# A change to a kernel

A Trainium2 kernel in Tile. Each change is traced through the code before it is run; then its result is given, and at the end why.

## The inputs

The reference program's inputs, by name, type and shape:

~~~text
x: float32 [16, 192, 64, 64]
L0_conv_ln1_w: float32 [192]
L0_conv_ln1_b: float32 [192]
L0_conv_in_proj_w: float32 [384, 192]
L0_conv_in_proj_b: float32 [384]
L0_conv_dw_k: float32 [192, 1, 3, 3]
L0_conv_le_k: float32 [192, 1, 3, 3]
L0_conv_decay_logits: float32 [4, 192]
L0_conv_mix_logits: float32 [4, 192]
L0_conv_input_scale: float32 [4, 192]
L0_conv_bn_w: float32 [192]
L0_conv_bn_b: float32 [192]
L0_conv_out_proj_w: float32 [192, 192]
L0_conv_out_proj_b: float32 [192]
L0_conv_ln2_w: float32 [192]
L0_conv_ln2_b: float32 [192]
L0_conv_fc1_w: float32 [768, 192]
L0_conv_fc1_b: float32 [768]
L0_conv_fc2_w: float32 [192, 768]
L0_conv_fc2_b: float32 [192]
L1_conv_w1: float32 [48, 192]
L1_conv_gamma: float32 [48]
L1_conv_beta: float32 [48]
L1_conv_running_mean: float32 [48]
L1_conv_running_var: float32 [48]
L1_conv_w2: float32 [1728, 48]
L1_conv_b2: float32 [1728]
L1_conv_bias: float32 [192]
~~~

## The kernel

This version passes the check below. Parts that the changes do not touch are left out, as marked.

~~~python
from contextlib import ExitStack
import concourse.bass as bass
import concourse.tile as tile
from concourse import mybir
from concourse.masks import make_identity
from concourse._compat import with_exitstack
F32 = mybir.dt.float32
AF = mybir.ActivationFunctionType
ALU = mybir.AluOpType
AX = mybir.AxisListType
PSUM = bass.MemoryType.PSUM
C = 192
HW = 64
NPIX = HW * HW
RW = HW + 2
CH = 512
CR = CH // HW
NCH = NPIX // CH
GR = 2 * CR
NG = HW // GR
NFC = 6
RED = 48
NTAP = 4
GC = 8
NCG = C // GC
BR = 16
NB = HW // BR
AR = CR // 2
PARTS = ((1, 6), (6, 12), (12, 18), (18, NCG))
(LN1W, LN1B, INB, GTB, DW, LE, DEC, MIX, ISC, BNW, BNB, OUTB, LN2W, LN2B, FC2B, BIAS, B2) = (
    0, 1, 2, 3, 4, 13, 22, 26, 30, 34, 35, 36, 37, 38, 39, 40, 41)
NPRM = 50
@with_exitstack
def conv_block_kernel(ctx: ExitStack, tc: tile.TileContext, x, prm, w_in, w_out, w_fc1, b_fc1, w_fc2, w1, bn1, w2, out):
    nc = tc.nc
    n_img_all = x.shape[0]
    n_pairs = n_img_all // 2
    n_half = n_img_all // 2
    xv = x.rearrange("b c h w -> b c (h w)")
    ov = out.rearrange("b c h w -> b c (h w)")
    HALF = (slice(0, 64), slice(64, 128))
    ORDER = {mybir.EngineType.PE, mybir.EngineType.DVE, mybir.EngineType.Activation, mybir.EngineType.SP,
             mybir.EngineType.Pool}
    def stt(o, in0, scalar, in1, **kw):
        nc.vector.scalar_tensor_tensor(o, in0, scalar, in1, ALU.mult, ALU.add, **kw)
    def load_cls3(dst, src):
        v = src.rearrange("(t p) n -> p t n", p=64)
        nc.sync.dma_start(dst[0:64], v)
        nc.sync.dma_start(dst[64:128], v)
    cp = ctx.enter_context(tc.tile_pool(name="const", bufs=1))
    dram = ctx.enter_context(tc.tile_pool(name="dram", bufs=1, space=bass.MemoryType.DRAM))
    GE = 2 * GC * BR
    pg_d = [dram.tile([n_half, NB, 2 * HW, (hi - lo) * GE], F32, tag=f"pg_d{i}", name=f"pg_d{i}")
            for i, (lo, hi) in enumerate(PARTS)]
    mixed_d = dram.tile([n_half, NB, 2 * HW, NCG, GC * BR], F32, tag="mixed_d", name="mixed_d")
    dv_d = dram.tile([NCG, 3, 128, GC], F32, tag="dv_d", name="dv_d")
    lv_d = dram.tile([NCG, 2, 5, 128, GC // 2], F32, tag="lv_d", name="lv_d")
    pt3 = cp.tile([128, 3, NPRM], F32, tag="pt3", name="pt3")
    eps5 = cp.tile([128, 1], F32, tag="eps5", name="eps5")
    eps6 = cp.tile([128, 1], F32, tag="eps6", name="eps6")
    k2 = ctx.enter_context(tc.tile_pool(name="k2", bufs=1))
    wo = k2.tile([128, C], F32, tag="wo", name="wo")
    wo2 = k2.tile([128, 3, 128], F32, tag="wo2", name="wo2")
    wf1 = k2.tile([128, 3, NFC * 128], F32, tag="wf1", name="wf1")
    wf2 = k2.tile([128, NFC, C], F32, tag="wf2", name="wf2")
    bf1 = k2.tile([128, NFC], F32, tag="bf1", name="bf1")
    w1t = k2.tile([128, 3, RED], F32, tag="w1t", name="w1t")
    w2t = k2.tile([RED, NTAP, C], F32, tag="w2t", name="w2t")
    b1 = k2.tile([RED, 4], F32, tag="b1", name="b1")
    s1 = k2.tile([RED, 1], F32, tag="s1", name="s1")
    pv = k2.tile([128, 2, NPRM], F32, tag="pv", name="pv")
    mean_bd = k2.tile([128, 128], F32, tag="mean_bd", name="mean_bd")
    def load_weights(k):
        if k == 0:
            for q in HALF:
                nc.gpsimd.memset(mean_bd[q, q], 1.0 / C)
            nc.sync.dma_start(wo, w_out[0:128])
            for q in HALF:
                nc.sync.dma_start(wo2[q, :, q], w_out[128:C].rearrange("k (t m) -> k t m", m=64))
        elif k == 1:
            load_cls3(wf1, w_fc1)
        elif k == 2:
            nc.sync.dma_start(wf2, w_fc2.rearrange("(m p) c -> p m c", p=128))
        elif k == 3:
            nc.sync.dma_start(bf1, b_fc1)
            load_cls3(w1t, w1)
            nc.sync.dma_start(w2t, w2[:, 0:NTAP, :])
# ... lines 88 to 92 left out
    def finish_weights(k, pb):
        if k == 0:
            nc.scalar.activation(s1, b1[:, 3:4], AF.Sqrt, bias=eps5[0:RED])
            nc.vector.reciprocal(s1, s1)
            nc.vector.tensor_mul(s1, s1, b1[:, 0:1])
            for m in range(NFC):
                for t in range(3):
                    nc.tensor.matmul(pb[:, m:m + 1], wf1[0:64, t, 128 * m:128 * m + 128],
                                     pt3[0:64, t, LN2B:LN2B + 1], start=(t == 0), stop=(t == 2))
            nc.vector.tensor_add(bf1, bf1, pb[:, 0:NFC])
        else:
            nc.vector.tensor_scalar_mul(wf1[:, k - 1], wf1[:, k - 1], pt3[:, k - 1, LN2W:LN2W + 1])
    n_blk = n_half * NB
    NPG = n_blk * GE
    lowp = ctx.enter_context(tc.tile_pool(name="low", bufs=1))
    low = lowp.tile([128, NPG + 5 * HW * (GC // 2)], F32, tag="low", name="low")
    pg_even = low[:, 0:NPG].rearrange("p (n k c j) -> p n k c j", k=2, c=GC, j=BR)
    lm_even = low[:, NPG:].rearrange("p (k m c) -> p k m c", k=5, m=HW)
    tiles3 = lambda a: a.rearrange("p (t n) -> p t n", t=3)
    y_low = low[:, 0:6 * CH].rearrange("p (t w e) -> p t w e", t=3, w=2)
    x2s = [tiles3(low[:, (6 + 3 * i) * CH:(9 + 3 * i) * CH]) for i in range(2)]
    mxs = [tiles3(low[:, (12 + 3 * i) * CH:(15 + 3 * i) * CH]) for i in range(2)]
    early = ExitStack()
    ce = early.enter_context(tc.tile_pool(name="early", bufs=1))
    ident = ce.tile([128, 128], F32, tag="ident", name="ident")
    ones = ce.tile([128, 128], F32, tag="ones", name="ones")
    bias_g = ce.tile([128, C], F32, tag="bias_g", name="bias_g")
    dec_b = ce.tile([128, 2, C // 2], F32, tag="dec_b", name="dec_b")
    bias_q = ce.tile([128, 3, C // 2], F32, tag="bias_q", name="bias_q")
    stats = ce.tile([128, C, 6], F32, tag="stats", name="stats")
    mask = ce.tile([128, 2, 1, HW], F32, tag="mask", name="mask")
    dev = ce.tile([128, 2, C], F32, tag="dev", name="dev")
    mats = [{"dm": ce.tile([128, 3, HW, GC], F32, tag=f"dm{i}", name=f"dm{i}")} for i in range(2)]
    mats[0]["lm"] = lm_even
    bn_sc = cp.tile([128, 2], F32, tag="bn_sc", name="bn_sc")
    bn_bi = cp.tile([128, 2], F32, tag="bn_bi", name="bn_bi")
    mv = cp.tile([128, 2, 2], F32, tag="mv", name="mv")
    def load_dm(g):
        for i, q in enumerate(HALF):
            v = dv_d[g, :, 0:1, :]
            src = bass.AP(v.tensor, v.offset, [[GC, HW], [128 * GC, 3], [1, HW * GC]])
            (nc.sync, nc.gpsimd)[i].dma_start(mats[g % 2]["dm"][q].rearrange("p k m c -> p k (m c)"), src)
    def load_lm(g):
        n = GC // 2
        for i, q in enumerate(HALF):
            v = lv_d[g, i, :, 0:1, :]
            src = bass.AP(v.tensor, v.offset, [[n, HW], [128 * n, 5], [1, HW * n]])
            (nc.sync, nc.gpsimd)[i].dma_start(mats[g % 2]["lm"][q].rearrange("p k m c -> p k (m c)"), src)
    def load_x2(n):
        p, c = divmod(n, NCH)
        lo, hi = c * CH, (c + 1) * CH
        for i, q in enumerate(HALF):
            nc.sync.dma_start(x2s[n % 2][q], xv[2 * p + i, :, lo:hi].rearrange("(t p) n -> p t n", p=64))
    def load_y(n, y, queue, ts=(0, 1, 2)):
        p, c = divmod(n, NCH)
        for t, q, i, c0 in ((0, slice(0, 128), 0, 0), (1, slice(0, 128), 1, 0), (2, HALF[0], 0, 128), (2, HALF[1], 1, 128)):
            if t in ts:
                nq = (q.stop - q.start) // 32
                ih, i8 = divmod(2 * p + i, n_half)
                v = mixed_d[i8, c // 2, HALF[ih]].rearrange("w g e -> w (g e)")[:, c0 * BR:(c0 + 32 * nq) * BR]
                for wh in range(2):
                    queue.dma_start(y[q, t, wh], v[32 * wh:32 * wh + 32].rearrange("w (q e) -> q w e", q=nq))
    with ExitStack() as stage:
        ka = stage.enter_context(tc.tile_pool(name="ka", bufs=1))
        wi = ka.tile([128, 3, NCG, 2, GC], F32, tag="wi", name="wi")
        lo = slice(0, 64)
        w0 = wf2.rearrange("p m c -> p (m c)").rearrange("p (t n) -> p t n", t=3)
        room = wf1.rearrange("p t m -> p (t m)")
        cut = lambda p, at_, n: room[0:p, at_:at_ + n]
        dg = cut(64, 768, 576).rearrange("p (t k n) -> p t k n", t=3, k=3)
        lnb = cut(64, 1344, 384).rearrange("p (t n) -> p t n", t=3)
        mean_w = cut(64, 0, 128)
        dcol, imp = cut(64, 1728, 64), cut(64, 1792, 64)
        indt, svt = cut(3, 1984, 128), cut(3, 2112, C)
        dec = ka.tile([64, 3, 4], F32, tag="dec", name="dec")
        gain = ka.tile([64, 3, 4], F32, tag="gain", name="gain")
        tmp = ka.tile([64, 3, 4], F32, tag="tmp", name="tmp")
        red = ka.tile([64, 3], F32, tag="red", name="red")
        bp = ka.tile([64, 3], F32, tag="bp", name="bp")
        sv = ka.tile([64, 3, 3, 3], F32, tag="sv", name="sv")
        ind = ka.tile([128, 3], F32, tag="ind", name="ind")
        gts = {}
        def bank():
            return psa.tile([128, CH], F32, tag="pb", name="pb")
        def projection_weights():
            by_group = lambda v: v.rearrange("p (k g c) -> p g k c", k=2, c=GC)
            flat = lambda v: v.rearrange("p g k c -> p (g k c)")
            for t in range(3):
                nc.vector.tensor_scalar_mul(wi[:, t], by_group(w0[:, t]), pt3[:, t, LN1W:LN1W + 1])
            pc = bank()
            for t in range(3):
                nc.tensor.matmul(pc[:, 0:2 * C], mean_w, flat(wi[lo, t]), start=(t == 0), stop=(t == 2))
            return lambda: [nc.vector.tensor_sub(flat(wi[:, t]), flat(wi[:, t]), pc[:, 0:2 * C]) for t in range(3)]
        def decays():
            nc.scalar.activation(dec, pt3[lo, :, DEC:DEC + 4], AF.Sigmoid)
            nc.vector.tensor_scalar(dec, dec, 0.05, 0.995, ALU.max, ALU.min)
            nc.scalar.activation(tmp, pt3[lo, :, ISC:ISC + 4], AF.Tanh)
            nc.vector.tensor_scalar_add(tmp, tmp, 1.0)
            nc.vector.tensor_reduce(red, pt3[lo, :, MIX:MIX + 4], AX.X, ALU.max)
            for t in range(3):
                nc.vector.tensor_scalar(gain[:, t], pt3[lo, t, MIX:MIX + 4], red[:, t:t + 1], None, ALU.subtract)
            nc.scalar.activation(gain, gain, AF.Exp)
        def gains():
            nc.vector.tensor_reduce(red, gain, AX.X, ALU.add)
            nc.vector.reciprocal(red, red)
            nc.vector.tensor_mul(gain, gain, tmp)
            nc.vector.tensor_scalar(tmp, dec, -1.0, 1.0, ALU.mult, ALU.add)
            nc.vector.tensor_mul(gain, gain, tmp)
            for t in range(3):
                nc.vector.tensor_scalar_mul(gain[:, t], gain[:, t], red[:, t:t + 1])
        def diagonals(t):
            for k, v in enumerate((pt3[lo, t, GTB:GTB + 1], dec[:, t, 2:3], dec[:, t, 3:4])):
                nc.vector.tensor_scalar_mul(dg[:, t, k], ident[lo, lo], v)
            nc.vector.tensor_scalar_mul(lnb[:, t], ones[lo], pt3[lo, t, LN1B:LN1B + 1])
        def gate_bias():
            pb = bank()
            for t in range(3):
                nc.tensor.matmul(pb[:, 0:C], lnb[:, t], w0[lo, t, C:2 * C], start=(t == 0), stop=False)
            for t in range(3):
                nc.tensor.matmul(pb[:, 64 * t:64 * t + 64], ones[lo], dg[:, t, 0], start=False, stop=(t == 2))
            nc.vector.tensor_copy(bias_g, pb[:, 0:C])
        def by_half(dst, src):
            for i, q in enumerate(HALF):
                nc.vector.tensor_copy(dst[q].rearrange("p (g c) -> p g c", c=GC // 2),
                                      src[q].rearrange("p (g i c) -> p g i c", i=2, c=GC // 2)[:, :, i])
        def decay_rows():
            pd = bank()[:, 0:2 * C].rearrange("p (k c) -> p k c", k=2)
            for t in range(3):
                for k in range(2):
                    nc.tensor.matmul(pd[:, k, 64 * t:64 * t + 64], ones[lo], dg[:, t, 1 + k],
                                     start=(t == 0 and k == 0), stop=(t == 2 and k == 1))
            for k in range(2):
                by_half(dec_b[:, k], pd[:, k])
        def projection_bias():
            pbp = bank()
            for t in range(3):
                for u in range(3):
                    nc.tensor.matmul(pbp[lo, t:t + 1], w0[lo, u, 64 * t:64 * t + 64], pt3[lo, u, LN1B:LN1B + 1],
                                     start=(u == 0), stop=(u == 2))
            nc.vector.tensor_add(bp, pbp[lo, 0:3], pt3[lo, :, INB])
            nc.vector.memset(ind, 1.0)
            nc.vector.tensor_add(ind[:, 1:2], ident[:, 63:64], ident[:, 127:128])
            nc.vector.tensor_add(ind[:, 2:3], ident[:, 0:1], ident[:, 64:65])
        def tap_sums(t):
            taps9 = pt3[lo, t, DW:DW + 9].rearrange("p (i j) -> p j i", j=3)
            for k, rr in enumerate((slice(0, 3), slice(1, 3), slice(0, 2))):
                nc.vector.tensor_reduce(sv[:, t, k, 1:3], taps9[:, 0::2, rr], AX.X, ALU.add)
                nc.vector.tensor_reduce(sv[:, t, k, 0:1], taps9[:, 1:2, rr], AX.X, ALU.add)
                nc.vector.tensor_add(sv[:, t, k, 0:1], sv[:, t, k, 0:1], sv[:, t, k, 1:2])
                nc.vector.tensor_add(sv[:, t, k, 0:1], sv[:, t, k, 0:1], sv[:, t, k, 2:3])
            nc.vector.tensor_scalar_mul(sv[:, t], sv[:, t], bp[:, t:t + 1])
            nc.vector.tensor_scalar_mul(sv[:, t, :, 1:3], sv[:, t, :, 1:3], -1.0)
        def columns():
            pi = bank()
            nc.tensor.transpose(pi[0:3, 0:128], ind, ident)
            nc.vector.tensor_copy(indt, pi[0:3, 0:128])
        def sums_across(k):
            pr = bank()
            for t in range(3):
                nc.tensor.transpose(pr[0:3, 64 * t:64 * t + 64], sv[:, t, k], ident[lo, lo])
            nc.vector.tensor_copy(svt, pr[0:3, 0:C])
        def conv_bias(k):
            pq = bank()
            nc.tensor.matmul(pq[:, 0:C], indt, svt, start=True, stop=True)
            by_half(bias_q[:, k], pq[:, 0:C])
        slot = lambda k: cut(64, 384 * (k % 2), 384).rearrange("p (t n) -> p t n", t=3)
        def vector(k):
            gv = slot(k)
            nc.vector.memset(gv, 0.0)
            if k < 3:
                nc.vector.tensor_copy(gv[:, :, 62:65], pt3[lo, :, DW + 3 * k:DW + 3 * k + 3])
            elif k < 6:
                le = pt3[lo, :, LE + 3 * (k - 3):LE + 3 * (k - 3) + 3]
                nc.vector.tensor_copy(gv[:, :, 62:65], le[:, :, ::-1])
            else:
                nc.vector.tensor_copy(gv[:, :, 63:64], gain[:, :, k - 4:k - 3])
        def runs(t):
            gv = slot(4)
            if t == 0:
                nc.vector.memset(imp, 0.0)
            for k, vec in ((0, gv[:, t, 63:127]), (1, gv[:, t, 63::-1])):
                run = cut(64, 1856 + 64 * k, 64)
                nc.vector.tensor_scalar_mul(dcol, ones[lo, 0:64], dec[:, t, k:k + 1])
                nc.vector.tensor_copy(imp[:, 0:1], gain[:, t, k:k + 1])
                nc.vector.tensor_tensor_scan(run, dcol, imp, 0.0, ALU.mult, ALU.add)
                nc.vector.tensor_add(vec, vec, run)
        def positions(k):
            pg = bank()
            for t in range(3):
                nc.tensor.transpose(pg[:, 64 * t:64 * t + 64], slot(k)[:, t], ident[lo, lo])
            gts[k] = ka.tile([128, C], F32, tag="gt", name="gt", bufs=2)
            nc.scalar.copy(gts[k], pg[:, 0:C])
        def store_vector(k, part):
            queue = (nc.sync, nc.gpsimd)[part % 2]
            if k < 3:
                n = NCG // 2
                queue.dma_start(dv_d[part * n:part * n + n, k].rearrange("g s c -> s g c"),
                                  gts[k].rearrange("s (g c) -> s g c", c=GC)[:, part * n:part * n + n])
            else:
                n = NCG // 4
                queue.dma_start(lv_d[part * n:part * n + n, :, k - 3].rearrange("g i s c -> s (g i) c"),
                                  gts[k].rearrange("s (g c) -> s g c", c=GC // 2)[:, 2 * part * n:2 * part * n + 2 * n])
        side = {}
        def beside(n, f, *args):
            side.setdefault(n, []).append((f, args))
# ... lines 298 to 307 left out
        for k in range(3):
            beside(11 + 2 * k, sums_across, k)
            beside(12 + 2 * k, conv_bias, k)
        for k, n in enumerate((9, 11, 13, 15, 19, 24, 28, 32)):
            beside(n, vector, k)
            if k == 4:
                for t in range(3):
                    beside(n + 1 + t, runs, t)
            end = n + (5 if k == 4 else 2)
            beside(end, positions, k)
            for part in range(2 if k < 3 else 4):
                beside(end + 1 + part, store_vector, k, part)
        for k in range(5):
# ... lines 321 to 323 left out
        beside(48, load_dm, 1)
        beside(50, lambda: finish_weights(0, bank()))
        for k in range(3):
            beside(51 + k, finish_weights, k + 1, None)
        xp = stage.enter_context(tc.tile_pool(name="xa", bufs=4))
        sp = stage.enter_context(tc.tile_pool(name="sa", bufs=2))
        stg = stage.enter_context(tc.tile_pool(name="stg", bufs=2))
        psa = stage.enter_context(tc.tile_pool(name="psa", bufs=1, space=PSUM))
        n_ac = n_pairs * NCH
        per = BR // AR
        xr = x.rearrange("b (t p) (j u r) w -> b u p t j (r w)", p=64, u=2, r=2)
        ast = [dict() for _ in range(n_ac)]
        stag = {}
        def load_a(n):
            blk, part = divmod(n, per)
            p, u = divmod(blk, 2)
            xa = xp.tile([128, 3, CH], F32, tag="xa", name="xa")
            for i, q in enumerate(HALF):
                for t in range(3):
                    (nc.sync, nc.gpsimd)[i].dma_start(
                        xa[q, t].rearrange("p (g n) -> p g n", n=128), xr[2 * p + i, u, :, t, part * AR:(part + 1) * AR])
            ast[n]["xa"] = xa
        def pixels(n, t, g):
            return ast[n]["xa"][:, t, g * 128:(g + 1) * 128]
        def turn(n):
            xt = psa.tile([128, 3, AR, 128], F32, tag="xt", name="ps_xt")
            for t in range(3):
                for g in range(AR):
                    nc.tensor.transpose(xt[:, t, g], pixels(n, t, g), ident)
            ast[n].update(xt=xt, st6=sp.tile([128, AR, 2, 6], F32, tag="st6", name="st6"),
                          mv=sp.tile([128, AR, 2, 2], F32, tag="mva", name="mva"))
        def variance(n, g):
            s = ast[n]
            for i, q in enumerate(HALF):
                nc.vector.bn_stats(s["st6"][:, g, i], s["xt"][:, :, g, q])
                nc.vector.bn_aggr(s["mv"][:, g, i], s["st6"][:, g, i])
        def deviation(n):
            rs = sp.tile([128, AR, 2], F32, tag="rsa", name="rsa")
            nc.scalar.activation(rs, ast[n]["mv"][:, :, :, 1], AF.Sqrt, bias=eps6)
            nc.vector.reciprocal(rs, rs)
            ast[n]["rs"] = rs
        def project(n):
            blk, part = divmod(n, per)
            if part == 0:
                both_i = stg.tile([128, 2, 2 * C, BR], F32, tag="stg", name="stg")
                stag[blk] = [both_i[:, i] for i in range(2)]
            for g in range(AR):
                ps = [psa.tile([128, 2 * C], F32, tag=f"pj{i}", name=f"ps_pj{i}", bufs=2) for i in range(2)]
                for t in range(3):
                    for i, q in enumerate(HALF):
                        nc.tensor.matmul(ps[i], pixels(n, t, g)[q], wi[q, t].rearrange("p g k c -> p (g k c)"),
                                         start=(t == 0), stop=(t == 2))
                if n + 1 < n_ac:
                    variance(n + 1, g)
                j, rs = part * AR + g, ast[n]["rs"]
                nc.vector.tensor_scalar_mul(stag[blk][0][:, :, j], ps[0], rs[:, g, 0:1])
                nc.scalar.activation(stag[blk][1][:, :, j], ps[1], AF.Copy, scale=rs[:, g, 1:2])
        def each(blk):
            p, u = divmod(blk, 2)
            for i in range(2):
                ih, i8 = divmod(2 * p + i, n_half)
                for par, q in enumerate(HALF):
                    yield i, par, q, i8, 2 * u + par, HALF[ih]
        def store_first(blk):
            for i, par, q, i8, b, qh in each(blk):
                (nc.gpsimd, nc.sync)[par].dma_start(pg_even[qh, i8 * NB + b].rearrange("p k c j -> p (k c j)"),
                                                    stag[blk][i][q, 0:2 * GC].rearrange("p o j -> p (o j)"))
        def store(blk, d, queues):
            lo_, hi_ = PARTS[d]
            for i, par, q, i8, b, qh in each(blk):
                queues[par].dma_start(pg_d[d][i8, b, qh],
                                      stag[blk][i][q, lo_ * 2 * GC:hi_ * 2 * GC].rearrange("p o j -> p (o j)"))
        with tc.manual_schedule(engines=ORDER):
# ... lines 397 to 418 left out
            for n in range(n_ac):
                if n + 3 < n_ac:
                    load_a(n + 3)
                blk, part = divmod(n, per)
                if blk:
                    if part == 0:
                        store_first(blk - 1)
                    store(blk - 1, part, (nc.gpsimd, nc.sync))
                    if part == per - 1:
                        stag.pop(blk - 1)
                if n + 1 < n_ac:
                    turn(n + 1)
# ... lines 431 to 433 left out
                for f, args in side.pop(n, ()):
                    f(*args)
            store_first(blk)
            store(blk, 0, (nc.gpsimd, nc.sync))
            for d in range(1, len(PARTS)):
                store(blk, d, (nc.gpsimd, nc.gpsimd))
    with ExitStack() as stage:
        pg_odd = []
        kb = stage.enter_context(tc.tile_pool(name="kb", bufs=1))
        pg_odd.append(kb.tile([128, n_blk, 2, GC, BR], F32, tag="pg_o0", name="pg_o0"))
        wb = stage.enter_context(tc.tile_pool(name="wb", bufs=2))
        kc = stage.enter_context(tc.tile_pool(name="kc", bufs=1))
        psb = stage.enter_context(tc.tile_pool(name="psb", bufs=2, space=PSUM))
        n_bp = C // 2
        hp_ = GC // 2
        grp = [dict() for _ in range(NCG)]
        bst = [dict() for _ in range(n_bp)]
        def load_pg(g):
            s = grp[g]
            if g == 2:
                pg_odd.append(kc.tile([128, n_blk, 2, GC, BR], F32, tag="pg_o1", name="pg_o1"))
            s["pg"] = pg_even if g % 3 == 0 else pg_odd[g % 3 - 1]
            if g:
                d = [lo_ <= g < hi_ for lo_, hi_ in PARTS].index(True)
                lo_ = (g - PARTS[d][0]) * GE
                nc.sync.dma_start(s["pg"].rearrange("p n k c j -> p n (k c j)"),
                                  pg_d[d][:, :, :, lo_:lo_ + GE].rearrange("i b p e -> p (i b) e"))
        def depthwise(k):
            g, c = divmod(k, hp_)
            s = grp[g]
            ps = psb.tile([128, 2, CH], F32, tag="d", name="ps_d", bufs=2)
            def part(di, src, dst, stop=False):
                for ih, q in enumerate(HALF):
                    for i, o in enumerate(HALF):
                        ch = c + hp_ * i
                        nc.tensor.matmul(dst(ps[o, ih]), mats[g % 2]["dm"][q, di + 1, :, ch], src(s["pg"][q, :, 0, ch]),
                                         start=(di == 0), stop=stop)
            blocks = lambda a: a.rearrange("p (i b) j -> p i b j", b=NB)
# ... lines 472 to 477 left out
            q = wb.tile([128, 2, CH], F32, tag="q", name="q", bufs=3)
# ... lines 479 to 483 left out
        def tables(k):
            bst[k]["tab"] = []
            for d in range(2):
                tab = wb.tile([128, 2 * CH], F32, tag=f"tab{d}", name=f"tab{d}")
                nc.scalar.activation(tab.rearrange("p (n h) -> p n h", h=HW), mask[:, d].broadcast_to([128, n_img_all, HW]),
                                     AF.Copy, scale=dec_b[:, d, k:k + 1])
                bst[k]["tab"].append(tab)
        def scans(k):
            q = bst[k]["q"].rearrange("p i n -> p (i n)")
            bst[k]["v"] = []
            for d in range(2):
                tab = bst[k]["tab"][d]
                v = wb.tile([128, 2, CH], F32, tag=f"v{d}", name=f"v{d}")
                vf = v.rearrange("p i n -> p (i n)")
                if d == 0:
                    nc.vector.tensor_tensor_scan(vf, tab, q, 0.0, ALU.mult, ALU.add)
                else:
                    nc.vector.tensor_tensor_scan(vf[:, ::-1], tab[:, ::-1], q[:, ::-1], 0.0, ALU.mult, ALU.add)
                bst[k]["v"].append(v)
        def lmul(k, m, src, dst, start, stop):
            g, c = divmod(k, hp_)
            for i, q in enumerate(HALF):
                for ih, o in enumerate(HALF):
                    nc.tensor.matmul(dst(bst[k]["ps"][i][o]), mats[g % 2]["lm"][q, m, :, c], src(q, ih), start=start, stop=stop)
        def local(k):
            bst[k]["ps"] = [psb.tile([128, CH], F32, tag="l", name="ps_l", bufs=4) for _ in range(2)]
            img = lambda a: a.rearrange("p (n h) -> p n h", h=HW)
            q = bst[k]["q"]
            lmul(k, 1, lambda h, ih: q[h, ih], lambda a: a, True, False)
            lmul(k, 0, lambda h, ih: img(q[h, ih])[:, :, 0:HW - 1], lambda a: img(a)[:, :, 1:HW], False, False)
            lmul(k, 2, lambda h, ih: img(q[h, ih])[:, :, 1:HW], lambda a: img(a)[:, :, 0:HW - 1], False, False)
        def vertical(k):
            for d in range(2):
                lmul(k, 3 + d, lambda h, ih: bst[k]["v"][d][h, ih], lambda a: a, False, d == 1)
        def sigmoid(k):
            g, c = divmod(k, hp_)
            bst[k]["sg"] = []
            for i in range(2):
                ch = c + hp_ * i
                n = g * GC + ch
                sg = wb.tile([128, CH], F32, tag="sg", name="sg", bufs=4)
                nc.scalar.activation(sg.rearrange("p (i j b) -> p i j b", b=NB, j=BR),
                                     grp[g]["pg"][:, :, 1, ch].rearrange("p (i b) j -> p i j b", b=NB),
                                     AF.Sigmoid, bias=bias_g[:, n:n + 1])
                bst[k]["sg"].append(sg)
        def gate(k):
            g, c = divmod(k, hp_)
            s = grp[g]
            blocks = lambda a: a.rearrange("p (n j) -> p n j", j=BR)
            for i in range(2):
                ch = c + hp_ * i
                o = s["pg"][:, :, 0, ch]
                nc.vector.tensor_mul(o, blocks(bst[k]["ps"][i]), blocks(bst[k]["sg"][i]))
                nc.vector.bn_stats(stats[:, g * GC + ch], o)
            bst[k].clear()
            if c == hp_ - 1:
                for i0, i1 in ((0, n_half),) if g < NCG - 1 else ((0, 2), (2, n_half)):
                    nc.gpsimd.dma_start(mixed_d[i0:i1, :, :, g].rearrange("i b p e -> p (i b) e"),
                                        s["pg"][:, i0 * NB:i1 * NB, 0].rearrange("p n c j -> p n (c j)"))
                s.clear()
        def batch_norm(cls):
            chs = (slice(0, 128), slice(128, C))[cls]
            n = chs.stop - chs.start
            means = stats.rearrange("p c (e k) -> p k e c", k=3)[:, 1, :, chs]
            sums2 = stats.rearrange("p c (e k) -> p k e c", k=3)[:, 2, :, chs]
            dv = dev[:, :, chs]
            pm = psb.tile([128, CH], F32, tag="l", name="pm", bufs=4)
            for e in range(2):
                nc.tensor.matmul(pm[:, 0:n], ones, means[:, e], start=(e == 0), stop=(e == 1))
            nc.vector.scalar_tensor_tensor(dv, pm[:, 0:n].unsqueeze(1).broadcast_to([128, 2, n]), -1.0 / 256.0, means,
                                           ALU.mult, ALU.add)
            nc.vector.tensor_mul(dv, dv, dv)
            nc.vector.scalar_tensor_tensor(dv, sums2, 2.0 / (n_half * HW), dv, ALU.mult, ALU.add)
            pq = psb.tile([128, CH], F32, tag="l", name="pq", bufs=4)
            for part in (slice(0, 128),) if cls == 0 else HALF:
                for j, src in enumerate((means, dv)):
                    for e in range(2):
                        nc.tensor.matmul(pq[part, j:j + 1], src[:, e], ones[:, 0:1], start=(e == 0), stop=(e == 1))
            nc.vector.tensor_scalar_mul(mv[:, cls], pq[:, 0:2], 1.0 / 256.0)
            sc, bi = bn_sc[:, cls:cls + 1], bn_bi[:, cls:cls + 1]
            nc.scalar.activation(sc, mv[:, cls, 1:2], AF.Sqrt, bias=eps5)
            nc.vector.reciprocal(sc, sc)
            nc.vector.tensor_mul(sc, sc, pv[:, cls, BNW:BNW + 1])
            nc.vector.tensor_mul(bi, sc, mv[:, cls, 0:1])
            nc.vector.tensor_sub(bi, pv[:, cls, BNB:BNB + 1], bi)
        with tc.manual_schedule(engines=ORDER):
            load_pg(0)
            load_pg(1)
            load_pg(2)
            mats[1]["lm"] = kc.tile([128, 5, HW, hp_], F32, tag="lm1", name="lm1")
            load_lm(1)
            for k in range(-2, n_bp + 1):
                if 0 <= k + 1 < n_bp:
                    tables(k + 1)
                if k >= 1:
                    vertical(k - 1)
                    gate(k - 1)
                    g, c = divmod(k, hp_)
                    if c == 0 and 0 < g < NCG - 1:
                        load_lm(g + 1)
                    if c == 0 and g + 2 < NCG:
                        load_pg(g + 2)
                    if c == hp_ - 2 and g + 2 < NCG:
                        load_dm(g + 2)
                if 0 <= k + 1 < n_bp:
# ... lines 589 to 591 left out
                if 0 <= k < n_bp:
                    local(k)
                    sigmoid(k)
                if k == n_bp - 5 * hp_:
                    batch_norm(0)
                if k == n_bp - hp_:
                    load_y(0, y_low, nc.sync, (0, 1))
                    load_x2(0)
                    load_x2(1)
            load_y(0, y_low, nc.sync, (2,))
            batch_norm(1)
    early.close()
    k3 = ctx.enter_context(tc.tile_pool(name="k3", bufs=1))
    n_img = 2
    ximg = [k3.tile([128, 3, HW + 1, RW], F32, tag=f"ximg{i}", name=f"ximg{i}") for i in range(n_img)]
    def border(xi):
        nc.gpsimd.memset(xi[:, :, 0:1], 0.0)
        nc.gpsimd.memset(xi[:, :, :, 0:1], 0.0)
        nc.gpsimd.memset(xi[:, :, :, RW - 1:RW], 0.0)
    spare = ximg[1].rearrange("p t h w -> p (t h w)")
    ys = {n // 2: spare[:, (n - 2) * 3 * CH:n * 3 * CH].rearrange("p (t w e) -> p t w e", t=3, w=2) for n in range(2, NCH, 2)}
    ys[0] = y_low
    pool2 = k3.tile([128, 3, 2], F32, tag="pool2", name="pool2")
    hp2 = ctx.enter_context(tc.tile_pool(name="h2", bufs=2))
    wp = ctx.enter_context(tc.tile_pool(name="w2", bufs=1))
    op = ctx.enter_context(tc.tile_pool(name="o2", bufs=2))
    ps2 = ctx.enter_context(tc.tile_pool(name="ps2", bufs=1, space=PSUM))
    n_ch = n_pairs * NCH
    NPS = NFC // 2
    st = [dict() for _ in range(n_ch)]
    pst = [dict() for _ in range(n_pairs)]
    def both(ps, w, rhs, start, stop):
        for i, q in enumerate(HALF):
            nc.tensor.matmul(ps[q], w(i), rhs(i), start=start, stop=stop)
    def img_of(n):
        r = 1 + (n % NCH) * CR
        return ximg[(n // NCH) % n_img][:, :, r:r + CR, 1:1 + HW]
    def rows(a):
        return a.rearrange("p (h w) -> p h w", w=HW)
    def load(n):
        if n >= 2:
            load_x2(n)
        st[n].update(x2=x2s[n % 2])
    def load_mixed(n):
        if n % 2 == 0 and n >= NCH:
            ys[n // 2] = y_low
            load_y(n, y_low, nc.sync)
    def unmix(n):
        c, y = n % NCH, ys[n // 2]
        mx = mxs[n % 2]
        r0 = (c % 2) * CR
        for t in range(3):
            blocks = y[:, t].rearrange("p wh (c j) -> p j wh c", j=BR)[:, r0:r0 + CR]
            nc.vector.transpose(mx[:, t].rearrange("p (r wh w) -> p r wh w", wh=2, w=32), blocks)
        st[n].update(mx=mx)
    def bn_gelu(n):
        mx = st[n]["mx"]
        nc.scalar.activation(mx[:, 0:2], mx[:, 0:2], AF.Gelu, bias=bn_bi[:, 0:1], scale=bn_sc[:, 0:1])
        nc.scalar.activation(mx[:, 2], mx[:, 2], AF.Gelu, bias=bn_bi[:, 1:2], scale=bn_sc[:, 1:2])
    def out_proj(n, t):
        s, img = st[n], img_of(n)
        ps = ps2.tile([128, CH], F32, tag="a", name="ps_o")
        both(ps, lambda i: wo[:, 64 * t:64 * t + 64], lambda i: s["mx"][:, i], True, False)
        both(ps, lambda i: wo2[:, t, HALF[i]], lambda i: s["mx"][:, 2], False, True)
        nc.vector.scalar_tensor_tensor(img[:, t], rows(ps), pt3[:, t, OUTB:OUTB + 1], rows(s["x2"][:, t]),
                                       ALU.add, ALU.add)
        if t == 1:
            s["sm"] = hp2.tile([128, CH], F32, tag="sm", name="sm")
            nc.vector.tensor_add(rows(s["sm"]), img[:, 0], img[:, 1])
        if t == 2:
            nc.vector.tensor_add(rows(s["sm"]), rows(s["sm"]), img[:, 2])
    def center(n):
        s = st[n]
        pm = ps2.tile([128, CH], F32, tag="a", name="ps_m")
        both(pm, lambda i: mean_bd[:, HALF[i]], lambda i: s["sm"], True, True)
        h = hp2.tile([128, 3, CH], F32, tag="h2", name="h2")
        nc.vector.tensor_sub(h.rearrange("p t (h w) -> p t h w", w=HW), img_of(n),
                             rows(pm).unsqueeze(1).broadcast_to([128, 3, CR, HW]))
        sq = wp.tile([128, 3, CH], F32, tag="sq2", name="sq2")
        nc.scalar.activation(sq, h, AF.Square)
        sm = hp2.tile([128, CH], F32, tag="sm", name="sm_sq")
# ... lines 673 to 675 left out
    def normalize(n):
        s = st[n]
        pw = ps2.tile([128, CH], F32, tag="a", name="ps_v")
        both(pw, lambda i: mean_bd[:, HALF[i]], lambda i: s["sm"], True, True)
        rs = hp2.tile([128, CH], F32, tag="rs2", name="rs2", bufs=1)
        nc.scalar.activation(rs, pw, AF.Sqrt, bias=eps6)
        nc.vector.reciprocal(rs, rs)
        nc.vector.tensor_mul(s["h"], s["h"], rs.unsqueeze(1).broadcast_to([128, 3, CH]))
    def first(n, k):
        s = st[n]
        s["gl", k] = []
        for m in (2 * k, 2 * k + 1):
            pf = ps2.tile([128, 2, CH], F32, tag="f1", name="ps_f1", bufs=2)
            for t in range(3):
                for i, q in enumerate(HALF):
                    nc.tensor.matmul(pf[:, i], wf1[q, t, 128 * m:128 * m + 128], s["h"][q, t],
                                     start=(t == 0), stop=(t == 2))
            gl = wp.tile([128, 2, CH], F32, tag="gl", name="gl", bufs=4)
            nc.scalar.activation(gl, pf, AF.Gelu, bias=bf1[:, m:m + 1])
            s["gl", k].append(gl)
    def second(n, k):
        s = st[n]
        if k == 0:
            s["po"] = [ps2.tile([128, CH], F32, tag="f2", name="ps_f2", bufs=3) for _ in range(3)]
        for j, gl in enumerate(s.pop(("gl", k))):
            m = 2 * k + j
            for t in range(3):
                both(s["po"][t], lambda i: wf2[:, m, 64 * t:64 * t + 64], lambda i: gl[:, i], m == 0, m == NFC - 1)
    def final(n):
        p, c = divmod(n, NCH)
        if c == 0:
            pst[p]["sums"] = hp2.tile([128, 3, NCH], F32, tag="sums", name="sums")
        img = img_of(n)
        for t in range(3):
            nc.vector.scalar_tensor_tensor(img[:, t], rows(st[n]["po"][t]), pt3[:, t, FC2B:FC2B + 1], img[:, t],
                                           ALU.add, ALU.add, accum_out=pst[p]["sums"][:, t, c:c + 1])
        st[n].clear()
    def pooled(p):
        s = pst[p]
        pool = hp2.tile([128, 3], F32, tag="pool", name="pool")
        nc.vector.tensor_reduce(pool, s["sums"], AX.X, ALU.add)
        for i, q in enumerate(HALF):
            nc.vector.tensor_scalar_mul(pool2[q, :, i], pool[q], 1.0 / NPIX)
    def squeeze(p):
        s = pst[p]
        pt = ps2.tile([128, CH], F32, tag="a", name="ps_t")
        for t in range(3):
            nc.tensor.matmul(pt[0:RED, 0:2], w1t[:, t], pool2[:, t], start=(t == 0), stop=(t == 2))
        red = hp2.tile([RED, 2], F32, tag="red2", name="red2")
        nc.vector.tensor_scalar(red, pt[0:RED, 0:2], b1[:, 2:3], s1, ALU.subtract, ALU.mult)
        nc.vector.tensor_scalar(red, red, b1[:, 1:2], 0.0, ALU.add, ALU.max)
        s["red"] = red
    def excite(p):
        s = pst[p]
        pk = ps2.tile([128, 3, NTAP, 1], F32, tag="a", name="ps_k")
        for t in range(3):
            for k in range(NTAP):
                both(pk[:, t, k], lambda i: w2t[:, k, 64 * t:64 * t + 64], lambda i: s["red"][:, i:i + 1], True, True)
        taps = hp2.tile([128, 3, NTAP], F32, tag="taps", name="taps")
        nc.vector.tensor_add(taps, pk[:, :, :, 0], pt3[:, :, B2:B2 + NTAP])
        s["taps"] = taps
    def dynamic(p, g, t):
        xi, taps, r = ximg[p % n_img], pst[p]["taps"], g * GR
        o = op.tile([128, GR, HW], F32, tag="o", name="o")
        for k in range(NTAP):
            src = xi[:, t, r + k // 3:r + k // 3 + GR, k % 3:k % 3 + HW]
            w = taps[:, t, k:k + 1]
            if k == 0:
                nc.scalar.activation(o, src, AF.Identity, bias=pt3[:, t, BIAS:BIAS + 1], scale=w)
            else:
                stt(o, src, w, o)
        for i, q in enumerate(HALF):
            nc.gpsimd.dma_start(ov[2 * p + i, 64 * t:64 * t + 64, r * HW:(r + GR) * HW], o[q].rearrange("p h w -> p (h w)"))
    def at(f, n, *a):
        if 0 <= n < n_ch:
            f(n, *a)
    pieces = []
    def piece():
        if pieces:
            dynamic(*pieces.pop(0))
    with tc.manual_schedule(engines=ORDER):
        for n in range(-3, n_ch + 2):
            ended = (n - 1) // NCH if n >= NCH and (n - 1) % NCH == NCH - 1 else None
            if n == -3:
                for c in range(2, NCH, 2):
                    load_y(c, ys[c // 2], nc.gpsimd)
                border(ximg[0])
                nc.vector.memset(pool2, 0.0)
            if n == NCH - 3:
                border(ximg[1])
            at(load, n + 3)
            at(unmix, n + 3)
# ... lines 768 to 770 left out
            at(out_proj, n + 2, 0)
            piece()
            at(second, n - 1, NPS - 1)
            at(final, n - 1)
            if ended is not None:
                pooled(ended)
            at(center, n + 1)
            at(first, n, 1)
            if ended is not None:
                squeeze(ended)
            at(out_proj, n + 2, 1)
            at(second, n, 0)
            piece()
            at(normalize, n + 1)
            at(first, n, 2)
            if ended is not None:
                excite(ended)
                pieces += [(ended, g, t) for g in range(NG) for t in range(3)]
            at(out_proj, n + 2, 2)
            at(second, n, 1)
        while pieces:
            piece()
def _layout(i):
    import numpy as np
    f = {k: np.asarray(v) for k, v in i.items()}
    p0, p1 = "L0_conv_", "L1_conv_"
    col = lambda v: v.reshape(C, -1)
    prm = [f[p0 + "ln1_w"], f[p0 + "ln1_b"], f[p0 + "in_proj_b"][:C], f[p0 + "in_proj_b"][C:], f[p0 + "dw_k"],
           f[p0 + "le_k"], f[p0 + "decay_logits"].T, f[p0 + "mix_logits"].T, f[p0 + "input_scale"].T, f[p0 + "bn_w"],
           f[p0 + "bn_b"], f[p0 + "out_proj_b"], f[p0 + "ln2_w"], f[p0 + "ln2_b"], f[p0 + "fc2_b"], f[p1 + "bias"],
           f[p1 + "b2"]]
    laid = {
        "x": f["x"],
        "prm": np.concatenate([col(v) for v in prm], axis=1),
        "w_in": f[p0 + "in_proj_w"].T,
        "w_out": f[p0 + "out_proj_w"].T,
        "w_fc1": f[p0 + "fc1_w"].T,
        "b_fc1": f[p0 + "fc1_b"].reshape(NFC, 128).T,
        "w_fc2": f[p0 + "fc2_w"].T,
        "w1": f[p1 + "w1"].T,
        "bn1": np.stack([f[p1 + n] for n in ("gamma", "beta", "running_mean", "running_var")], axis=1),
        "w2": f[p1 + "w2"].reshape(C, 9, RED).transpose(2, 1, 0),
    }
    return {k: np.ascontiguousarray(v) for k, v in laid.items()}
def kernel(**inputs):
# ... lines 816 to 819 left out
    for name, a in _layout(inputs).items():
        arrays[f"in_{name}_dram"] = a
        args.append(nc.dram_tensor(f"in_{name}_dram", a.shape, mybir.dt.from_np(a.dtype), kind="ExternalInput").ap())
    args.append(nc.dram_tensor("out_0_dram", inputs["x"].shape, F32, kind="ExternalOutput").ap())
# ... lines 824 to 828 left out
~~~

## The check

Each version is built for the chip and then run in the instruction-level simulator with its race detector on. The run must end, and the outputs must be finite and agree with the reference within bounds. A version can fail by a data race, a semaphore race, a deadlock, NaN or inf, wrong values, a read of memory that it has not written, or a refusal by the build. The simulator fills memory that was never written with NaN and refuses most reads of bytes that still belong to an earlier tile. Tile gives a tile its slot at its first write; tiles of one tag take their slots in the order in which the code first writes them, while other ready work may be reordered; a deadlock over slots is found when the kernel is built.

## Change 1, to the kernel above

~~~diff
--- before.py
+++ after.py
@@ -58,6 +58,7 @@
     pt3 = cp.tile([128, 3, NPRM], F32, tag="pt3", name="pt3")
     eps5 = cp.tile([128, 1], F32, tag="eps5", name="eps5")
     eps6 = cp.tile([128, 1], F32, tag="eps6", name="eps6")
+    ident = cp.tile([128, 128], F32, tag="ident", name="ident")
     k2 = ctx.enter_context(tc.tile_pool(name="k2", bufs=1))
     wo = k2.tile([128, C], F32, tag="wo", name="wo")
     wo2 = k2.tile([128, 3, 128], F32, tag="wo2", name="wo2")
@@ -114,14 +115,12 @@
     mxs = [tiles3(low[:, (12 + 3 * i) * CH:(15 + 3 * i) * CH]) for i in range(2)]
     early = ExitStack()
     ce = early.enter_context(tc.tile_pool(name="early", bufs=1))
-    ident = ce.tile([128, 128], F32, tag="ident", name="ident")
     ones = ce.tile([128, 128], F32, tag="ones", name="ones")
     bias_g = ce.tile([128, C], F32, tag="bias_g", name="bias_g")
     dec_b = ce.tile([128, 2, C // 2], F32, tag="dec_b", name="dec_b")
     bias_q = ce.tile([128, 3, C // 2], F32, tag="bias_q", name="bias_q")
     stats = ce.tile([128, C, 6], F32, tag="stats", name="stats")
     mask = ce.tile([128, 2, 1, HW], F32, tag="mask", name="mask")
-    dev = ce.tile([128, 2, C], F32, tag="dev", name="dev")
     mats = [{"dm": ce.tile([128, 3, HW, GC], F32, tag=f"dm{i}", name=f"dm{i}")} for i in range(2)]
     mats[0]["lm"] = lm_even
     bn_sc = cp.tile([128, 2], F32, tag="bn_sc", name="bn_sc")
@@ -143,7 +142,7 @@
         lo, hi = c * CH, (c + 1) * CH
         for i, q in enumerate(HALF):
             nc.sync.dma_start(x2s[n % 2][q], xv[2 * p + i, :, lo:hi].rearrange("(t p) n -> p t n", p=64))
-    def load_y(n, y, queue, ts=(0, 1, 2)):
+    def load_y(n, y, queues, ts=(0, 1, 2)):
         p, c = divmod(n, NCH)
         for t, q, i, c0 in ((0, slice(0, 128), 0, 0), (1, slice(0, 128), 1, 0), (2, HALF[0], 0, 128), (2, HALF[1], 1, 128)):
             if t in ts:
@@ -151,7 +150,13 @@
                 ih, i8 = divmod(2 * p + i, n_half)
                 v = mixed_d[i8, c // 2, HALF[ih]].rearrange("w g e -> w (g e)")[:, c0 * BR:(c0 + 32 * nq) * BR]
                 for wh in range(2):
-                    queue.dma_start(y[q, t, wh], v[32 * wh:32 * wh + 32].rearrange("w (q e) -> q w e", q=nq))
+                    vw = v[32 * wh:32 * wh + 32].rearrange("w (q e) -> q w e", q=nq)
+                    if len(queues) == 1:
+                        queues[0].dma_start(y[q, t, wh], vw)
+                    else:
+                        for b in range(nq):
+                            p0 = q.start + 32 * b
+                            queues[b % 2].dma_start(y[p0:p0 + 32, t, wh], vw[b])
     with ExitStack() as stage:
         ka = stage.enter_context(tc.tile_pool(name="ka", bufs=1))
         wi = ka.tile([128, 3, NCG, 2, GC], F32, tag="wi", name="wi")
@@ -280,7 +285,7 @@
             pg = bank()
             for t in range(3):
                 nc.tensor.transpose(pg[:, 64 * t:64 * t + 64], slot(k)[:, t], ident[lo, lo])
-            gts[k] = ka.tile([128, C], F32, tag="gt", name="gt", bufs=2)
+            gts[k] = ka.tile([128, C], F32, tag="gt", name="gt", bufs=4)
             nc.scalar.copy(gts[k], pg[:, 0:C])
         def store_vector(k, part):
             queue = (nc.sync, nc.gpsimd)[part % 2]
@@ -327,7 +332,7 @@
             beside(51 + k, finish_weights, k + 1, None)
         xp = stage.enter_context(tc.tile_pool(name="xa", bufs=4))
         sp = stage.enter_context(tc.tile_pool(name="sa", bufs=2))
-        stg = stage.enter_context(tc.tile_pool(name="stg", bufs=2))
+        stg = [stage.enter_context(tc.tile_pool(name=f"stg{i}", bufs=1)) for i in range(2)]
         psa = stage.enter_context(tc.tile_pool(name="psa", bufs=1, space=PSUM))
         n_ac = n_pairs * NCH
         per = BR // AR
@@ -365,7 +370,7 @@
         def project(n):
             blk, part = divmod(n, per)
             if part == 0:
-                both_i = stg.tile([128, 2, 2 * C, BR], F32, tag="stg", name="stg")
+                both_i = stg[blk % 2].tile([128, 2, 2 * C, BR], F32, tag="stg", name="stg")
                 stag[blk] = [both_i[:, i] for i in range(2)]
             for g in range(AR):
                 ps = [psa.tile([128, 2 * C], F32, tag=f"pj{i}", name=f"ps_pj{i}", bufs=2) for i in range(2)]
@@ -443,6 +448,7 @@
         pg_odd.append(kb.tile([128, n_blk, 2, GC, BR], F32, tag="pg_o0", name="pg_o0"))
         wb = stage.enter_context(tc.tile_pool(name="wb", bufs=2))
         kc = stage.enter_context(tc.tile_pool(name="kc", bufs=1))
+        late = {}
         psb = stage.enter_context(tc.tile_pool(name="psb", bufs=2, space=PSUM))
         n_bp = C // 2
         hp_ = GC // 2
@@ -521,7 +527,7 @@
             for i in range(2):
                 ch = c + hp_ * i
                 n = g * GC + ch
-                sg = wb.tile([128, CH], F32, tag="sg", name="sg", bufs=4)
+                sg = wb.tile([128, CH], F32, tag="sg", name="sg", bufs=2)
                 nc.scalar.activation(sg.rearrange("p (i j b) -> p i j b", b=NB, j=BR),
                                      grp[g]["pg"][:, :, 1, ch].rearrange("p (i b) j -> p i j b", b=NB),
                                      AF.Sigmoid, bias=bias_g[:, n:n + 1])
@@ -546,7 +552,7 @@
             n = chs.stop - chs.start
             means = stats.rearrange("p c (e k) -> p k e c", k=3)[:, 1, :, chs]
             sums2 = stats.rearrange("p c (e k) -> p k e c", k=3)[:, 2, :, chs]
-            dv = dev[:, :, chs]
+            dv = late["dev"][:, :, chs]
             pm = psb.tile([128, CH], F32, tag="l", name="pm", bufs=4)
             for e in range(2):
                 nc.tensor.matmul(pm[:, 0:n], ones, means[:, e], start=(e == 0), stop=(e == 1))
@@ -572,6 +578,7 @@
             load_pg(2)
             mats[1]["lm"] = kc.tile([128, 5, HW, hp_], F32, tag="lm1", name="lm1")
             load_lm(1)
+            late["dev"] = kc.tile([128, 2, C], F32, tag="dev", name="dev")
             for k in range(-2, n_bp + 1):
                 if 0 <= k + 1 < n_bp:
                     tables(k + 1)
@@ -595,10 +602,10 @@
                 if k == n_bp - 5 * hp_:
                     batch_norm(0)
                 if k == n_bp - hp_:
-                    load_y(0, y_low, nc.sync, (0, 1))
+                    load_y(0, y_low, (nc.sync,), (0, 1))
                     load_x2(0)
                     load_x2(1)
-            load_y(0, y_low, nc.sync, (2,))
+            load_y(0, y_low, (nc.sync, nc.gpsimd), (2,))
             batch_norm(1)
     early.close()
     k3 = ctx.enter_context(tc.tile_pool(name="k3", bufs=1))
@@ -635,7 +642,7 @@
     def load_mixed(n):
         if n % 2 == 0 and n >= NCH:
             ys[n // 2] = y_low
-            load_y(n, y_low, nc.sync)
+            load_y(n, y_low, (nc.sync,))
     def unmix(n):
         c, y = n % NCH, ys[n // 2]
         mx = mxs[n % 2]
@@ -650,7 +657,7 @@
         nc.scalar.activation(mx[:, 2], mx[:, 2], AF.Gelu, bias=bn_bi[:, 1:2], scale=bn_sc[:, 1:2])
     def out_proj(n, t):
         s, img = st[n], img_of(n)
-        ps = ps2.tile([128, CH], F32, tag="a", name="ps_o")
+        ps = ps2.tile([128, CH], F32, tag="f2", name="ps_o", bufs=3) if n < 2 else ps2.tile([128, CH], F32, tag="a", name="ps_o")
         both(ps, lambda i: wo[:, 64 * t:64 * t + 64], lambda i: s["mx"][:, i], True, False)
         both(ps, lambda i: wo2[:, t, HALF[i]], lambda i: s["mx"][:, 2], False, True)
         nc.vector.scalar_tensor_tensor(img[:, t], rows(ps), pt3[:, t, OUTB:OUTB + 1], rows(s["x2"][:, t]),
@@ -746,6 +753,27 @@
                 stt(o, src, w, o)
         for i, q in enumerate(HALF):
             nc.gpsimd.dma_start(ov[2 * p + i, 64 * t:64 * t + 64, r * HW:(r + GR) * HW], o[q].rearrange("p h w -> p (h w)"))
+    def dynamic_last(p, g, t, dg):
+        xi, taps, r = ximg[p % n_img], pst[p]["taps"], g * GR
+        o = wp.tile([128, GR, HW], F32, tag="gl", name="ol", bufs=4)
+        src = lambda k, r0, nr: xi[:, t, r0 + k // 3:r0 + k // 3 + nr, k % 3:k % 3 + HW]
+        if dg is None:
+            for k in range(NTAP):
+                w = taps[:, t, k:k + 1]
+                if k == 0:
+                    nc.scalar.activation(o, src(k, r, GR), AF.Identity, bias=pt3[:, t, BIAS:BIAS + 1], scale=w)
+                else:
+                    stt(o, src(k, r, GR), w, o)
+        else:
+            ps = ps2.tile([128, 2, CH], F32, tag="f1", name="ps_d", bufs=2)
+            for h in range(2):
+                for k in range(NTAP):
+                    nc.tensor.matmul(rows(ps[:, h]), dg[:, k], src(k, r + h * CR, CR), start=(k == 0), stop=(k == NTAP - 1))
+            nc.scalar.activation(o.rearrange("p h w -> p (h w)"), ps.rearrange("p k n -> p (k n)"), AF.Identity,
+                                 bias=pt3[:, t, BIAS:BIAS + 1])
+        for i, q in enumerate(HALF):
+            (nc.sync if dg is None else nc.gpsimd).dma_start(ov[2 * p + i, 64 * t:64 * t + 64, r * HW:(r + GR) * HW],
+                                                             o[q].rearrange("p h w -> p (h w)"))
     def at(f, n, *a):
         if 0 <= n < n_ch:
             f(n, *a)
@@ -756,9 +784,9 @@
     with tc.manual_schedule(engines=ORDER):
         for n in range(-3, n_ch + 2):
             ended = (n - 1) // NCH if n >= NCH and (n - 1) % NCH == NCH - 1 else None
+            if n + 5 < NCH and (n + 5) % 2 == 0:
+                load_y(n + 5, ys[(n + 5) // 2], (nc.sync, nc.gpsimd) if n == -3 else (nc.gpsimd,))
             if n == -3:
-                for c in range(2, NCH, 2):
-                    load_y(c, ys[c // 2], nc.gpsimd)
                 border(ximg[0])
                 nc.vector.memset(pool2, 0.0)
             if n == NCH - 3:
@@ -788,8 +816,13 @@
                 pieces += [(ended, g, t) for g in range(NG) for t in range(3)]
             at(out_proj, n + 2, 2)
             at(second, n, 1)
-        while pieces:
-            piece()
+        dg = mxs[0].rearrange("p t n -> p (t n)")[:, 0:NTAP * 128].rearrange("p (k m) -> p k m", k=NTAP)
+        for k in range(NTAP):
+            nc.vector.tensor_scalar_mul(dg[:, k], ident, pst[n_pairs - 1]["taps"][:, 2, k:k + 1])
+        for g in range(NG):
+            dynamic_last(n_pairs - 1, g, 0, None)
+            dynamic_last(n_pairs - 1, g, 2, dg)
+            dynamic_last(n_pairs - 1, g, 1, None)
 def _layout(i):
     import numpy as np
     f = {k: np.asarray(v) for k, v in i.items()}
~~~

### Trace

1. Hunks in order.
 - `ident` moves from `early` to `const` (512 B per partition, now kept to the end). `dev` leaves `early`.
 - `load_y` takes a tuple `queues`. With two queues it splits each transfer into 32-partition pieces.
 - Tag `gt` goes from 2 to 4 buffers.
 - `stg` becomes two pools with one buffer each, picked by `blk % 2`.
 - `late["dev"]` is made in `kc`, and `batch_norm` uses it.
 - Tag `sg` goes from 4 to 2 buffers.
 - The calls of `load_y` pass tuples.
 - `out_proj` for n < 2 takes PSUM tag `f2`.
 - `dynamic_last` is new: tags `gl` and `f1`, with `dg` in `mxs[0]`.
 - The loads of `ys` for 2, 4 and 6 are spread over the loop.
 - `while pieces` is replaced by a loop over all g and t of the last pair.

2. Space, last stage. `vf` has 2·CH = 1024 values in rows of 64, so `n_img_all` is 16, `n_half` 8, `n_pairs` 8 and `n_ch` 64.
 - const: 608 + 5·32 + 512 = 1280.
 - k2: 768+1536+9216+4608+32+576+3072+32+32+416+512 = 20800.
 - low: (8192+1280)·4 = 37888.
 - k3: 2·51488 + 32 = 103008.
 - h2: 4096+12288+2048+192+64+64+128 = 18880.
 - w2: 6144+16384 = 22528. o2: 8192.
 
 The sum is 212576. The Trainium skill's SBUF page gives 224 KiB less 16 KiB of scratch, about 208 KiB, so a few hundred bytes remain. `center` is partly left out, but its printed lines use tags already counted.

3. Space, first stage: 59968 for const, k2 and low; early 20608; ka 8096 with four `gt`; xa 24576; sa 576; stg 98304. The total is 212128. `gt` gained 1536 and `dev` gave up 1536, so this equals the passing total. The middle stage is 201920. Space holds in all three.

4. Does the split in `load_y` place the same bytes? `vw` is [nq, 32, 512], and `vw[b]` is [32, 512] for window columns w. The unsplit copy puts (b, w) on partition `q.start + 32*b + w`. `p0 = q.start + 32 * b` gives that; for `HALF[1]`, 64 and 96. The bytes match, and the pieces are disjoint.

5. When are the spread loads issued? `n + 5 < NCH` and even: n = -3 loads 2, n = -1 loads 4, n = 1 loads 6. `unmix(n+3)` reads `ys[1]` first at n = -1, `ys[2]` at n = 1, `ys[3]` at n = 3. Each load stands earlier in the code. They land in `ximg[1]`, whose `border` comes at n = 5, after `unmix(7)` at n = 4. The tile dependencies cover this.

6. Can `sg` with two buffers deadlock? `sigmoid(k)` takes two tiles; in iteration k, `gate(k - 1)` stands before `sigmoid(k)`. So the slots wait only on earlier DVE work, which needs `vertical(k-1)` and earlier activations. `depthwise` is partly left out, but its q for k-1 belongs to an earlier trip. No cycle appears.

7. `stg` pools: block 2 takes the slot of block 0, whose stores are all issued during block 1 (parts 0 to 3 with `store(blk - 1, part, ...)`). This is the same rotation as two buffers of one tag.

8. `dev`: the first access is the `scalar_tensor_tensor` write to `dv` in `batch_norm(0)`; the multiply and the matmul read the same slice afterwards. `late["dev"]` is set before the loop. The tile lives in `kc`, open until the stage ends. Written before read.

9. `out_proj` in `f2`: tiles 0 to 5 come from n = 0 and 1, at trips -2 and -1. `second(0, 0)` takes three more at trip 0, after every stt that reads the earlier ones. PSUM is `a` 1 + `f1` 4 + `f2` 3 = 8 banks, unchanged.

10. `dg`: 4·128 values at the head of `mxs[0]`, whose last reader is `out_proj(62, 2)` at trip 60. `dg[:, k]` is a diagonal of taps for t = 2, written by DVE before the matmuls. The matmul gives tap times pixel per partition. Does 0 times NaN leak in? `src` rows reach 48+8+1+8 = 65 and columns reach 66, all written by `border` or `final`, so the values are finite. Each h has its own bank with its own `start`; the output is 512 columns. Bias is added by ACT reading two banks, as `first` already does.

11. Slots for `ol`: 12 tiles in `gl` with four slots; the first four wait on the matmuls of `second` that read the last Gelu tiles, the later ones on the DMAs of earlier `ol` tiles. Those matmuls and DMAs depend on earlier instructions only. `f1` rotates likewise. `taps` of pair 7 stays live.

12. Which pieces are left when the tail starts? `ended` is 7 at n = 64, and there `pieces` gains 12 entries after both `piece()` calls. The range ends at n = 65, where two `piece()` calls run `dynamic(7, 0, 0)` and `dynamic(7, 0, 1)`. Ten entries are dropped, and the tail covers all g and t. So nothing is missing, but two output regions are written twice.

13. Is that double write ordered? `dynamic` stores through `nc.gpsimd`; `dynamic_last` with `dg is None` stores the same regions of `ov` through `nc.sync`, from other SBUF tiles. The Trainium skill's DMA page says that DMAs are ordered only by waiting on a completion semaphore. The values agree, since both run the same activation and stts, so no wrong number follows. Whether the order exists depends on Tile recording the write-after-write on `out`, an argument tensor rather than a pool tile. Tile claims all semaphores, tracking accesses through tile histories; no printed line settles whether `out` has one. Lines 768 to 770 are left out, so the count of pieces rests on the printed lines.

14. Weighing. Space, slots, indices and operands close. The riskiest new access is the second store to the (g 0, t 0) and (g 0, t 1) regions of pair 7. If Tile tracks `out`, the `nc.sync` store waits for the earlier one and the data are equal; if not, the detector reports a data race. Tile's claim to generate every dependency makes a pass the likelier forecast, with the race as the main alternative.

Verdict before the run: it passes the check (chance of passing: 64 in 100).

### Result

The version passed the check. It also gave the right result on a Trainium2 chip.

## Why change 1 passed

A near version read memory that it had not written, or went out of bounds:

~~~text
RuntimeError: Attempt to read data for sbuf tensor ximg1_12250 (id: 998) accessed memory that's potentially conflicting with
  - tab1_12068 (line 493, id: 983)
  - tab1_12131 (line 493, id: 990)
~~~

From that version to this one:

~~~diff
--- before.py
+++ after.py
@@ -785,5 +785,5 @@
         for n in range(-3, n_ch + 2):
             ended = (n - 1) // NCH if n >= NCH and (n - 1) % NCH == NCH - 1 else None
-            if n <= 0 and n + 5 < NCH and (n + 5) % 2 == 0:
+            if n + 5 < NCH and (n + 5) % 2 == 0:
                 load_y(n + 5, ys[(n + 5) // 2], (nc.sync, nc.gpsimd) if n == -3 else (nc.gpsimd,))
             if n == -3:
~~~

The riskiest place is the spread loading of `ys`, whose entries 1 to 3 are views of `ximg[1]`. The kernel used to issue all three loads at n = -3. The change issues them under `if n + 5 < NCH and (n + 5) % 2 == 0:`. With NCH = 8 that holds at n = -3, -1 and 1, for chunks 2, 4 and 6. `at(unmix, n + 3)` first reads those views at n = -1, 1 and 3, so every view is loaded two trips before it is read.

The near version added `n <= 0`. That drops the trip n = 1, so `load_y(6, ...)` is never issued and floats 6144 to 9215 of `spare` keep old bytes. The message names a read of `ximg1` over memory of two `tab1` tiles, middle-stage tables from `wb`. It does not name the reading instruction; likely it is `nc.vector.transpose` in `unmix(6)` at n = 3.

The deciding rule comes from the message and the check's description: most reads of tile bytes that this tile has not written, and that still belong to an earlier tile, are refused, and this read was. The three trips come from the code.

The trace in hindsight. Step 5 decided it: it ran the guard for n = -3, -1 and 1 and set each load before its `unmix`. Step 14 ranked the double store of two output regions above this place. That double store is in the passing version. The pass shows that the race detector reported nothing there, so step 13's doubt is settled for the checker; because both stores carry equal data, the right result on the chip does not show their order. Steps 2, 6, 12 and 13 touched left-out lines and said so, or rested on the printed part; the totals 212576, 212128 and 201920 recount the same.

To carry over. When loads issued together are spread over loop trips behind a condition, list the trips that satisfy it and match each load to the first read of its bytes; one lost trip leaves an earlier tile's data in the view.
